# A change to a kernel

A Trainium2 kernel in Tile. Each change is traced through the code before it is run; then its result is given, and at the end why.

## The inputs

From the reference program:

~~~python
kernel_name = 'mk_adj_resnorm_d2_adj_512_bfedf4'
def setup_inputs(seed: int = 0):
    np.random.seed(seed)
    _w = jnp.asarray
    def _rec_inputs():
        import jax
        import jax.numpy as jnp
        _gk = jax.random.key(seed)
        x = -0.0003929 + 0.9999 * jax.random.normal(jax.random.fold_in(_gk, 1), (64, 256, 512), jnp.float32)
        _a = jax.random.bernoulli(jax.random.fold_in(_gk, 2), 0.125, (64, 256, 256))
        _a = jnp.logical_or(_a, jnp.swapaxes(_a, -1, -2))
        _a = jnp.logical_or(_a, jnp.eye(256, dtype=bool))
        _af = _a.astype(jnp.float32)
        _af = _af * jax.random.uniform(jax.random.fold_in(_gk, 3), (64, 256, 256), jnp.float32, 0.05, 1)
        adj = _af
        _nm = jnp.ones((64, 256), dtype=bool)
        nodemask = jnp.where(_nm, 1.0, 0.0).astype(jnp.float32)
        return x, adj, nodemask
    x, adj, nodemask = _rec_inputs()
    def _L0_gnn_setup():
        import jax, jax.numpy as jnp
        import numpy as np
        EPS = 1e-06
        key = jax.random.key(seed)
        k1, k2, k3 = jax.random.split(key, 3)
        B, N, F, O = (8, 4096, 512, 512)
        x = jax.random.normal(k1, (B, N, F), dtype=jnp.float32)
        adj = jax.random.uniform(k2, (B, N, N), dtype=jnp.float32)
        W = jax.random.normal(k3, (O, 2 * F), dtype=jnp.float32) * (1.0 / np.sqrt(2 * F))
        return {'x': x, 'adj': adj, 'W': W}
    _L0_gnn_all = _L0_gnn_setup()
    _L0_gnn_in = {k: v for k, v in _L0_gnn_all.items() if k in ('W', )}
    del _L0_gnn_all
    def _L1_gnn_setup():
        import jax, jax.numpy as jnp
        import numpy as np
        B, N, IN_DIM, ATT_DIM = (2, 8192, 512, 512)
        key = jax.random.key(seed)
        k1, k2, k3, k4 = jax.random.split(key, 4)
        X = jax.random.normal(k1, (B, N, IN_DIM), dtype=jnp.float32)
        adj = jax.random.uniform(k2, (B, N, N), dtype=jnp.float32)
        mask = jnp.ones((B, N), dtype=jnp.float32)
        Wqk = jax.random.normal(k3, (IN_DIM, 2 * ATT_DIM), dtype=jnp.float32) / np.sqrt(IN_DIM)
        Wv = jax.random.normal(k4, (IN_DIM, IN_DIM), dtype=jnp.float32) / np.sqrt(IN_DIM)
        return {'X': X, 'adj': adj, 'mask': mask, 'Wqk': Wqk, 'Wv': Wv}
    _L1_gnn_all = _L1_gnn_setup()
    _L1_gnn_in = {k: v for k, v in _L1_gnn_all.items() if k in ('Wqk', 'Wv', )}
    del _L1_gnn_all
    return {
        "x": x,
        "adj": adj,
        "nodemask": nodemask,
        "L0_gnn_W": _L0_gnn_in["W"],
        "L1_gnn_Wqk": _L1_gnn_in["Wqk"],
        "L1_gnn_Wv": _L1_gnn_in["Wv"],
    }
~~~

## The kernel

This version passes the check below.

~~~python
from collections import deque
from contextlib import ExitStack
import concourse.bass as bass
import concourse.tile as tile
from concourse import mybir
from concourse._compat import with_exitstack
from concourse.masks import make_identity
F32 = mybir.dt.float32
BF16 = mybir.dt.bfloat16
AF = mybir.ActivationFunctionType
OP = mybir.AluOpType
AX = mybir.AxisListType
P = 128
Q = 32
DEG_EPS = 1e-6
LN_EPS = 1e-5
A11, A21, A12, A22 = ((u, v) for u in range(2) for v in range(2))
S1, S2, S3, S4 = range(4)
class Side:
    def __init__(self, pool, name):
        self.pool, self.name = pool, name
        self.a = pool.tile([P, 2, 2, 2, 2, P], F32, name=name)
        self.s = self.i = None
    def open_sums(self):
        self.s = self.pool.tile([P, 2, 4, 2, P], F32, name=self.name + "_s")
        self.i = self.pool.tile([P, 4, 3, P], F32, name=self.name + "_i")
    def block(self, s, ks):
        return self.s[:, ks, s] if isinstance(s, int) else self.a[:, ks, s[0], :, s[1]]
    def chunk(self, s, k, e):
        return self.s[:, k, s, e] if isinstance(s, int) else self.a[:, k, s[0], e, s[1]]
    def first_row(self, k, e):
        return self.a[:, k, :, e, 0]
@with_exitstack
def resnorm_kernel(
    ctx: ExitStack,
    tc: tile.TileContext,
    x: bass.AP,
    x_t: bass.AP,
    adj: bass.AP,
    adj_t: bass.AP,
    mask_t: bass.AP,
    w_t: bass.AP,
    wqk_t: bass.AP,
    wv: bass.AP,
    out: bass.AP,
):
    nc = tc.nc
    B, N, F = x.shape
    A = wqk_t.shape[0] // 2
    NT, NF, NA = N // P, F // P, A // P
    H, HF = NF // 2, F // 2
    NP = B // 2
    assert NT == 2 and NF == 4 and B % 2 == 0
    inv_scale = 1.0 / float(A) ** 0.5
    nc.scalar.preload_act_table_set("natural_log_exp_and_others")
    const = ctx.enter_context(tc.tile_pool(name="const", bufs=1))
    pool = ctx.enter_context(tc.tile_pool(name="pool", bufs=1))
    small = ctx.enter_context(tc.tile_pool(name="small", bufs=4))
    psum = ctx.enter_context(tc.tile_pool(name="psum", bufs=1, space=bass.MemoryType.PSUM))
    dram = ctx.enter_context(tc.tile_pool(name="dram", bufs=2, space=bass.MemoryType.DRAM))
    banks = [[psum.tile([P, F], F32, name=f"bank{2 * n + k}") for k in range(2)] for n in range(4)]
    (adjs, rows, xs, Xs, rdegs, sumsA, sumsM, owns, ys, zs, aggs, vs, x1Ts, scores, columns, rows_d, rows_w,
     probs) = ({} for _ in range(18))
    late_work, spare = deque(), [0.0]
    def tick(us):
        spare[0] = min(spare[0] + us, 1.5)
        while late_work and spare[0] > 0.0:
            cost, work = late_work.popleft()
            spare[0] -= cost
            work()
    def flush():
        while late_work:
            late_work.popleft()[1]()
    def soon(us=0.7):
        spare[0] -= us
    def run(order, **units):
        for name in order.split():
            units[name].pop(0)()
    vector, placed = [None], [None]
    def mm(ps, a, b, start=False):
        i = nc.tensor.matmul(ps, a, b, start=start, stop=True, skip_group_check=True)
        tc.keep_in_program_order(i)
    def first(out, in_):
        return tc.keep_in_program_order(nc.sync.dma_start(out, in_))
    dma = [first]
    def load_adj(j):
        adjs[j] = pool.tile([P, 2, NT, N], F32, name="adj", bufs=2)
        for k in range(2):
            dma[0](adjs[j][:, k], adj_t[2 * j + k].rearrange("(t p) i -> p t i", p=P))
    def load_rows(j):
        rows[j] = pool.tile([P, 2 * NT * F], F32, name="turn")[:, :2 * NT * N].rearrange(
            "p (k t n) -> p k t n", k=2, t=NT)
        for k in range(2):
            dma[0](rows[j][:, k], adj[2 * j + k].rearrange("(t p) j -> p t j", p=P))
    def load_x(j):
        xs[j] = pool.tile([P, 2, NT, F], F32, name="x")
        for k in range(2):
            dma[0](xs[j][:, k], x[2 * j + k].rearrange("(t p) f -> p t f", p=P))
    def load_xT(j):
        Xs[j] = Side(pool, "xT")
        for k in range(2):
            dma[0](Xs[j].a[:, k].rearrange("p h e t n -> p (h e) (t n)"),
                   x_t[2 * j + k].rearrange("(c p) n -> p c n", p=P))
    w0 = const.tile([P, 2 * NF, F], F32, name="w0")
    w1 = const.tile([P, 2 * NF, F], F32, name="w1")
    setup = ExitStack()
    sp = setup.enter_context(tc.tile_pool(name="setup", bufs=1))
    wqk = sp.tile([P, 2 * NA, F], F32, name="wqk")
    for a in range(NA):
        src = wqk_t.rearrange("(h a p) f -> a p h f", p=P, h=2)[a]
        first(wqk.rearrange("p (h a) f -> a p h f", h=2)[a], src)
    w0_of = w_t.rearrange("(k h p) o -> k p h o", p=P, h=H)
    for k in (0, 2):
        first(w0[:, k * H:(k + 1) * H, :], w0_of[k])
    load_xT(0)
    for k in (3, 1):
        first(w0[:, k * H:(k + 1) * H, :], w0_of[k])
    load_adj(0)
    load_rows(0)
    load_x(0)
    mask_sb = const.tile([P, B, NT], F32, name="mask_sb")
    first(mask_sb, mask_t)
    first(w1[:, NF:, :], wv.rearrange("(c p) o -> p c o", p=P))
    dma[0] = nc.sync.dma_start
    ident = const.tile([P, P], F32, name="ident")
    make_identity(nc, ident)
    eps = const.tile([P, 1], F32, name="eps")
    nc.vector.memset(eps, LN_EPS)
    wide = [const.tile([P, Q], F32, name=f"wide{k}") for k in (0, 1)]
    for w in wide:
        nc.vector.memset(w, 0.0)
    ones = const.tile([1, P], BF16, name="ones")
    nc.vector.memset(ones, 1.0)
    def fill(pair):
        for k in range(2):
            mm(pair[k].rearrange("p (a n) -> p a n", n=P), ones,
               ones[:, None, :].to_broadcast([1, F // P, P]), start=True)
    for pair in banks:
        fill(pair)
    def weight_product(c, ps):
        def unit(a):
            def go():
                mm(ps, wqk[:, a, c * P:(c + 1) * P], wqk[:, NA + a, :], start=(a == 0))
                if a == NA - 1:
                    nc.scalar.copy(w1[:, c, :], ps)
                tick(0.85)
            return go
        return [unit(a) for a in range(NA)]
    def weight_sums(w, name):
        b11, b21, b12, b22 = (w[:, k * H:(k + 1) * H, :] for k in range(4))
        t1, t2, t4 = (const.tile([P, H, F], F32, name=f"{name}{k}") for k in (1, 2, 4))
        it = const.tile([P, 3, 3, HF], F32, name=f"{name}i")
        sides = {"B22": b22, "T2": t2, "T3": b12, "T4": t4}
        nc.vector.tensor_sub(t1, b12, b11)
        nc.vector.tensor_sub(t2, b22, t1)
        nc.vector.tensor_sub(b12, b22, b12)
        nc.vector.tensor_sub(t4, b21, t2)
        both = w[:, :NF, :].rearrange("p (h e) f -> p h e f", h=2)
        for b, k in ((both, slice(0, 2)), (t1[:, None], slice(2, 3))):
            c11, c12, c21, c22 = (b[:, :, e, h * HF:(h + 1) * HF] for e in range(2) for h in range(2))
            i1, i2, i4 = (it[:, r, k] for r in range(3))
            nc.vector.tensor_sub(i1, c12, c11)
            nc.vector.tensor_sub(i2, c22, i1)
            nc.vector.tensor_sub(c12, c22, c12)
            nc.vector.tensor_sub(i4, c21, i2)
        for n, (p, b) in enumerate((("P1", b11), ("P2", b21), ("P5", t1))):
            sides[p] = {"B11": b[:, 0, :HF], "B21": b[:, 1, :HF], "B22": b[:, 1, HF:], "T3": b[:, 0, HF:],
                        "T1": it[:, 0, n], "T2": it[:, 1, n], "T4": it[:, 2, n]}
        return sides
    def outer_sums(X, eng, ks=slice(0, 2)):
        if X.s is None:
            X.open_sums()
        a = lambda s: X.block(s, ks)
        eng.tensor_add(a(S1), a(A21), a(A22))
        eng.tensor_sub(a(S2), a(S1), a(A11))
        eng.tensor_sub(a(S3), a(A11), a(A21))
        eng.tensor_sub(a(S4), a(A12), a(S2))
    def inner_sums(X, eng):
        for ks, b in ((slice(0, 2), X.first_row), (slice(2, 3), lambda k, e: X.s[:, k, S1:S1 + 1, e])):
            a11, a12, a21, a22 = (b(k, e) for k in range(2) for e in range(2))
            i = [X.i[:, r, ks] for r in range(4)]
            eng.tensor_add(i[0], a21, a22)
            eng.tensor_sub(i[1], i[0], a11)
            eng.tensor_sub(i[2], a11, a21)
            eng.tensor_sub(i[3], a12, i[1])
    def adj_sums(j):
        a, s = adjs[j], pool.tile([P, 4, 2, P], F32, name="sa", bufs=2)
        a11, a21, a12, a22 = (a[:, :, t, h * P:(h + 1) * P] for t in range(2) for h in range(2))
        nc.gpsimd.tensor_add(s[:, 0], a21, a22)
        nc.gpsimd.tensor_sub(s[:, 1], s[:, 0], a11)
        nc.gpsimd.tensor_sub(s[:, 2], a11, a21)
        nc.gpsimd.tensor_sub(s[:, 3], a12, s[:, 1])
        return {"A11": a11, "A12": a12, "A22": a22, "S1": s[:, 0], "S2": s[:, 1], "S3": s[:, 2], "S4": s[:, 3]}
    def mask_adj(j):
        for k in range(2):
            for t in range(NT):
                nc.scalar.activation(adjs[j][:, k, t], adjs[j][:, k, t], AF.Copy,
                                     scale=mask_sb[:, 2 * j + k, t:t + 1])
    def degrees(j):
        deg = small.tile([P, 2, NT], F32, name="deg")
        r = rows.pop(j)
        for k in range(2):
            for t in range(NT):
                nc.scalar.activation(r[:, k, t], r[:, k, t], AF.Copy, accum_out=deg[:, k, t:t + 1])
        rdegs[j] = small.tile([P, 2, NT], F32, name="rdeg")
        nc.vector.tensor_scalar(rdegs[j], deg, DEG_EPS, None, op0=OP.max)
        nc.vector.reciprocal(rdegs[j], rdegs[j])
    def inner(p, X, sides, w, q, done=lambda fifth: None):
        n, block = {"P1": (0, A11), "P2": (1, A12), "P5": (2, S1)}[p]
        b = sides[p]
        s = lambda r: X.i[:, r, n]
        lo, hi = w[:, :HF], w[:, HF:]
        fifth = small.tile([P, HF], F32, name="fifth", bufs=2)
        def first_two():
            mm(hi, s(0), b["T1"], start=True)
            mm(lo, X.chunk(block, 0, 0), b["B11"])
            nc.scalar.copy(q[0][:, :HF], lo)
            tick(0.85)
        def second():
            mm(lo, s(1), b["T2"])
            nc.scalar.copy(q[0][:, HF:], lo)
            tick(0.43)
        def third():
            mm(lo, s(2), b["T3"])
            nc.scalar.copy(q[1].rearrange("p (h f) -> p h f", h=2),
                           lo[:, None, :].to_broadcast([P, 2, HF]))
            nc.scalar.copy(fifth, hi)
            mm(q[0][:, :HF], X.chunk(block, 0, 1), b["B21"])
            tick(0.85)
        def last_two():
            mm(q[1][:, :HF], X.chunk(block, 1, 1), b["T4"])
            mm(q[0][:, HF:], s(3), b["B22"])
            if p != "P2":
                for k in range(2):
                    nc.vector.tensor_add(q[k][:, HF:], q[k][:, HF:], fifth)
                soon(0.8)
            done(fifth)
            tick(0.85)
        return [first_two, second, third, last_two]
    def add_fifth(to, fifth):
        return nc.vector.tensor_add(to, to, fifth[:, None, :].to_broadcast([P, 2, HF])).ins
    def outer(ps, k, X, slot, b, done=None):
        def unit(e):
            def go():
                mm(ps[k], X.chunk(slot, k, e), b[:, e])
                if e == H - 1 and done:
                    done(k)
                tick(0.85)
            return go
        return [unit(e) for e in range(H)]
    def sums_T(val):
        b11, b12, b21, b22 = (val[:, :, t, h * HF:(h + 1) * HF] for t in range(NT) for h in range(2))
        tv = pool.tile([P, 4, 2, HF], F32, name="tv")
        t1, t2, t3, t4 = (tv[:, r] for r in range(4))
        nc.vector.tensor_sub(t1, b12, b11)
        nc.vector.tensor_sub(t2, b22, t1)
        nc.vector.tensor_sub(t3, b22, b12)
        nc.vector.tensor_sub(t4, b21, t2)
        soon(4.0)
        return {"B11": b11, "B21": b21, "B22": b22, "T1": t1, "T2": t2, "T3": t3, "T4": t4}
    def gather(a, w, dst, u, p5, p2):
        r11, r12, r21, r22 = (dst[:, :, t, h * HF:(h + 1) * HF] for t in range(NT) for h in range(2))
        def twice(ps, s, b, start=True):
            for k in range(2):
                mm(ps[:, k * HF:(k + 1) * HF], a[s][:, k], w[b][:, k], start=start and k == 0)
        def of(ps):
            return ps.rearrange("p (k f) -> p k f", k=2)
        def u1():
            twice(u, "A11", "B11")
            nc.scalar.copy(r11, of(u))
            tick(0.85)
        def g2():
            twice(p2, "A12", "B21")
            nc.vector.tensor_add(r11, of(p2), r11)
            soon()
            tick(0.85)
        def g5():
            twice(p5, "S1", "T1")
            tick(0.85)
        def u2():
            twice(u, "S2", "T2", start=False)
            nc.scalar.copy(r12, of(u))
            tick(0.85)
        def u3():
            twice(u, "S3", "T3", start=False)
            nc.scalar.copy(r22, of(u))
            nc.vector.tensor_add(r22, of(p5), r22)
            soon()
            tick(0.85)
        def g3():
            twice(p5, "S4", "B22", start=False)
            nc.vector.tensor_add(r12, of(p5), r12)
            soon()
            tick(0.85)
        def u4():
            twice(u, "A22", "T4", start=False)
            nc.scalar.copy(r21, of(u))
            tick(0.85)
        return dict(a=[u1], b=[g2], c=[g5], d=[u2], e=[u3], f=[g3], g=[u4])
    def layer_norm(src, mv, n):
        def stats(t):
            st = small.tile([P, 6], F32, name="st")
            nc.vector.bn_stats(st, src[:, t])
            nc.vector.bn_aggr(mv[:, t], st)
        def scale():
            rstd = small.tile([P, n], F32, name="rstd")
            nc.scalar.activation(rstd, mv[:, :, 1], AF.Ln, bias=eps)
            nc.scalar.activation(rstd, rstd, AF.Exp, scale=-0.5)
            shift = small.tile([P, n], F32, name="shift")
            nc.vector.scalar_tensor_tensor(shift, mv[:, :, 0], -1.0, rstd, op0=OP.mult, op1=OP.mult)
            for t in range(n):
                nc.scalar.activation(src[:, t], src[:, t], AF.Identity, bias=shift[:, t:t + 1],
                                     scale=rstd[:, t:t + 1])
        return [(0.8, lambda t=t: stats(t)) for t in range(n)], [(0.2, scale)]
    def norm0(j):
        own, z, rdeg = owns[j], zs.pop(j), rdegs.pop(j)
        x1Ts[j] = Side(pool, "x1T")
        work = []
        def combine(k, t):
            o = own[:, k, t]
            nc.vector.scalar_tensor_tensor(o, z[:, k, t], rdeg[:, k, t:t + 1], o, op0=OP.mult, op1=OP.add)
            nc.vector.scalar_tensor_tensor(o, o, 0.0, xs[j][:, k, t], op0=OP.max, op1=OP.add)
        for k in range(2):
            mv = small.tile([P, NT, 2], F32, name="mv")
            stats, scale = layer_norm(own[:, k], mv, NT)
            for t in range(NT):
                work += [(1.5, lambda k=k, t=t: combine(k, t)), stats[t]]
            work += scale
        if j < NP - 1:
            work.append((0.0, lambda: late_work.extendleft(reversed(transpose_rows(j)))))
        late_work.extend(work)
    def transpose_rows(j):
        sq = pool.tile([P, 2 * NT * F], F32, name="turn").rearrange(
            "p (b k c t q) -> p b k c t q", b=P // Q, k=2, c=NF, t=NT)
        to = x1Ts[j].a.rearrange("f k h e t (a q) -> f (k h e t) a q", q=Q)
        def turn(k, t):
            nc.vector.transpose(sq[:, :, k, :, t].rearrange("p b c q -> p c b q"), owns[j][:, k, t])
        def place():
            for a in range(P // Q):
                for b in range(P // Q):
                    placed[0] = nc.sync.dma_start(
                        to[b * Q:(b + 1) * Q, :, a],
                        sq[a * Q:(a + 1) * Q, b].rearrange("p k c t q -> p (k c t) q")).ins
        return [(0.7, lambda k=k, t=t: turn(k, t)) for k in range(2) for t in range(NT)] + [(0.0, place)]
    def scale_scores(j, to):
        nc.vector.scalar_tensor_tensor(to, scores.pop(j), inv_scale, mask_sb[:, 2 * j:2 * j + 2, :],
                                       op0=OP.mult, op1=OP.mult)
    def send_scores(j):
        w = columns[j] = wide[j % 2]
        scale_scores(j, w[:, :2 * NT].rearrange("p (k t) -> p k t", k=2))
        turned = small.tile([P, Q], F32, name="turned", bufs=2)
        nc.vector.transpose(turned, w)
        soon(0.4)
        d = dram.tile([2 * NT, P], F32, name="d")
        for a in range(P // Q):
            nc.sync.dma_start(d[:, a * Q:(a + 1) * Q], turned[a * Q:a * Q + 2 * NT, :])
        rows_d[j] = d
    def fetch_scores(j):
        row, d = small.tile([P, 2, N], F32, name="row", bufs=1), rows_d.pop(j)
        rows_w[j] = row
        with tc.issue_after(placed[0]):
            nc.sync.dma_start(row, d.rearrange("(k t) p -> k (t p)", k=2).partition_broadcast(P))
    def softmax(j):
        w, row = columns.pop(j), rows_w.pop(j)
        top = small.tile([P, 2], F32, name="top")
        nc.vector.reduce_max(top, row, axis=AX.X, negate=True)
        total = small.tile([P, 2], F32, name="total")
        p = probs[j] = small.tile([P, 2, NT], F32, name="probs", bufs=2)
        for k in range(2):
            nc.scalar.activation(row[:, k], row[:, k], AF.Exp, bias=top[:, k:k + 1],
                                 accum_out=total[:, k:k + 1])
            nc.scalar.activation(p[:, k], w[:, k * NT:(k + 1) * NT], AF.Exp, bias=top[:, k:k + 1])
        nc.vector.reciprocal(total, total)
        nc.vector.tensor_tensor(p, p, total[:, :, None].to_broadcast([P, 2, NT]), op=OP.mult)
    def finish(j):
        v, x1 = vs[j], owns.pop(j)
        work = []
        def add(k, t):
            nc.vector.scalar_tensor_tensor(v[k][:, t], v[k][:, t], probs[j][:, k, t:t + 1], x1[:, k, t],
                                           op0=OP.mult, op1=OP.add)
        def store(k):
            nc.sync.dma_start(out[2 * j + k].rearrange("(t p) f -> p t f", p=P), v[k])
        for k in range(2):
            mv = small.tile([P, NT, 2], F32, name="mv")
            stats, scale = layer_norm(v[k], mv, NT)
            for t in range(NT):
                work += [(0.7, lambda k=k, t=t: add(k, t)), stats[t]]
            work += scale + [(0.0, lambda k=k: store(k))]
        late_work.extend(work)
    def turn_last(X, x1, k, ps):
        for t in range(NT):
            for c in range(NF):
                tc.keep_in_program_order(
                    nc.tensor.transpose(ps[t][:, c * P:(c + 1) * P], x1[:, k, t, c * P:(c + 1) * P], ident))
            copy = nc.scalar.copy if t else nc.vector.tensor_copy
            copy(X.a[:, k, :, :, t].rearrange("p h e m -> p (h e) m"), ps[t].rearrange("p (c m) -> p c m", c=NF))
    def softmax_last(j, k, w, ps):
        wr = ps[0][:1, :N]
        for t in range(NT):
            tc.keep_in_program_order(nc.tensor.transpose(wr[:, t * P:(t + 1) * P], w[:, k, t:t + 1], ident))
        top = small.tile([1, 1], F32, name="top1", bufs=2)
        nc.vector.reduce_max(top, wr, axis=AX.X, negate=True)
        e = small.tile([P, HF], F32, name="fifth", bufs=2)[:1]
        total = small.tile([1, 1], F32, name="total1", bufs=2)
        nc.scalar.activation(e, wr, AF.Exp, bias=top, accum_out=total)
        nc.vector.reciprocal(total, total)
        nc.vector.tensor_scalar(e, e, total, None, op0=OP.mult)
        for t in range(NT):
            tc.keep_in_program_order(
                nc.tensor.transpose(ps[1][:, t:t + 1], e[:, t * P:(t + 1) * P], ident[:1, :1]))
        nc.vector.tensor_copy(probs[j][:, k], ps[1][:, :NT])
    def layer0(j, o, u, y):
        own, yt = owns[j], ys[j]
        def after_p1(fifth):
            for k in range(2):
                nc.scalar.copy(own[:, k, 0], u[k])
        def after_p2(fifth):
            for k in range(2):
                nc.vector.tensor_add(own[:, k, 0], o[k], own[:, k, 0])
            vector[0] = add_fifth(own[:, :, 0, HF:], fifth)
            soon(2.1)
        def after_p6(k):
            nc.scalar.copy(yt[:, k, 0], u[k])
        def after_p7(k):
            nc.scalar.copy(yt[:, k, 1], u[k])
            add = nc.vector.tensor_add(yt[:, k, 1], y[k], yt[:, k, 1])
            if k == 1:
                tc.keep_in_program_order(add)
            vector[0] = add.ins
            soon()
        def after_p4(k):
            nc.scalar.copy(own[:, k, 1], u[k])
        def after_p3(k):
            nc.vector.tensor_add(yt[:, k, 0], y[k], yt[:, k, 0])
            soon()
        return after_p1, after_p2, after_p3, after_p4, None, after_p6, after_p7
    def layer1(j, q, o, u, y):
        v, agg = vs[j], aggs[j]
        sc = scores[j] = small.tile([P, 2, NT], F32, name="scores", bufs=3)
        def dot(a, k, t):
            nc.vector.scalar_tensor_tensor(a, a, 1.0, agg[:, k, t], op0=OP.mult, op1=OP.mult,
                                           accum_out=sc[:, k, t:t + 1])
            soon()
        def after_p1(fifth):
            for k in range(2):
                nc.scalar.copy(q[:, k], u[k])
        def after_p2(fifth):
            for k in range(2):
                nc.vector.tensor_add(q[:, k], o[k], q[:, k])
            add_fifth(q[:, :, HF:], fifth)
            soon(2.1)
        def after_p6(k):
            nc.scalar.copy(v[k][:, 0], u[k])
        def after_p7(k):
            nc.scalar.copy(v[k][:, 1], u[k])
            nc.vector.tensor_add(v[k][:, 1], y[k], v[k][:, 1])
            soon()
        def after_agg():
            for k in range(2):
                dot(q[:, k], k, 0)
        def after_p4(k):
            dot(u[k], k, 1)
        def after_p3(k):
            nc.vector.tensor_add(v[k][:, 0], y[k], v[k][:, 0])
            soon()
        return after_p1, after_p2, after_p3, after_p4, after_agg, after_p6, after_p7
    def pairs(ps, X, slot, b, done):
        return outer(ps, 0, X, slot, b, done) + outer(ps, 1, X, slot, b, done)
    wp = banks[2]
    run("m m m m n n n n", m=weight_product(0, wp[0]), n=weight_product(1, wp[1]))
    W0 = weight_sums(w0, "t0_")
    outer_sums(Xs[0], nc.vector)
    inner_sums(Xs[0], nc.gpsimd)
    sumsA[0] = adj_sums(0)
    degrees(0)
    W1 = None
    pu, py, pf, pw = banks
    open1 = None
    late = None
    for j in range(NP):
        if j == 1:
            setup.close()
            late = ctx.enter_context(tc.tile_pool(name="late", bufs=1))
            W1 = weight_sums(w1, "t1_")
        X = Xs.pop(j)
        owns[j] = pool.tile([P, 2, NT, F], F32, name="own", bufs=3)
        if j > 0:
            load_adj(j)
            sumsA[j] = adj_sums(j)
        u, y, o = pf, pu, py
        if j == 0:
            rest = weight_product(2, py[0]) + weight_product(3, py[1])
            open1 = rest[:6]
        elif j == 1:
            open1 = [lambda: None] * 6
        ys[j] = pool.tile([P, 2, NT, F], F32, name="y")
        a1, a2, a3, a4, _, a6, a7 = layer0(j, o, u, y)
        run("i f i f f i f i", i=inner("P1", X, W0, pw[0], u, a1), f=open1)
        if j > 1:
            send_scores(j - 2)
        p6, p7 = pairs(u, X, S2, W0["T2"], a6), pairs(u, X, S3, W0["T3"], a7)
        run("i f i f p i p i", i=inner("P5", X, W0, pw[1], y), f=open1, p=p6)
        if j > 0:
            flush()
        if j > 1:
            fetch_scores(j - 2)
        if j > 0:
            with tc.issue_after(placed[0]):
                load_x(j)
        if j == 0:
            run("m m", m=rest[6:])
        run("i f i f f i f i", i=inner("P2", X, W0, pw[0], o, a2), f=p6 + p7[:2])
        if j > 0:
            with tc.issue_after(vector[0]):
                outer_sums(x1Ts[j - 1], nc.vector)
                inner_sums(x1Ts[j - 1], nc.gpsimd)
        p4, p3 = pairs(u, X, A22, W0["T4"], a4), pairs(y, X, S4, W0["B22"], a3)
        run("a a b b", a=p7[2:], b=p4)
        if j > 1:
            with tc.issue_after(vector[0]):
                softmax(j - 2)
            soon(1.5)
            finish(j - 2)
        run("c c c c b b", b=p4, c=p3)
        T = sums_T(ys[j])
        if j + 1 < NP:
            load_xT(j + 1)
            load_rows(j + 1)
        zs[j] = pool.tile([P, 2, NT, F], F32, name="z")
        g = gather(sumsA.pop(j), T, zs[j], pw[1], pw[0], o[0])
        if j == 0:
            run("a b c d e f g", **g)
        else:
            u2, o2, y2 = pf, pu, py
            Y = x1Ts.pop(j - 1)
            vs[j - 1] = [late.tile([P, NT, F], F32, name="v", bufs=2) for _ in range(2)]
            aggs[j - 1] = late.tile([P, 2, NT, F], F32, name="agg")
            b1, b2, b3, b4, b5, b6, b7 = layer1(j - 1, ys[j][:, :, 0], o2, u2, y2)
            p2 = inner("P2", Y, W1, o[0], o2, b2)
            h = pairs(u2, Y, S2, W1["T2"], b6)
            run("i a i b i c i d k e h k h g k h f k h", i=inner("P1", Y, W1, o[1], u2, b1), k=p2, h=h, **g)
        flush()
        norm0(j)
        mask_adj(j)
        sumsM[j] = adj_sums(j)
        if j + 1 < NP:
            outer_sums(Xs[j + 1], nc.gpsimd)
            inner_sums(Xs[j + 1], nc.gpsimd)
            degrees(j + 1)
        if j > 0:
            T = sums_T(owns[j - 1])
            g = gather(sumsM.pop(j - 1), T, aggs[j - 1], pw[0], pu[1], pu[0])
            open1 = pairs(u2, Y, A22, W1["T4"], b4) + pairs(y2, Y, S4, W1["B22"], b3)
            run("i a i b i c i d h h e h h g p f p", p=open1, i=inner("P5", Y, W1, pw[1], y2),
                h=pairs(u2, Y, S3, W1["T3"], b7), **g)
            b5()
            pu, pf = pf, pu
    j = NP - 1
    X = x1Ts[j]
    run("f f f f f f", f=open1)
    send_scores(j - 1)
    fetch_scores(j - 1)
    flush()
    T = sums_T(owns[j])
    for k in range(2):
        turn_last(X, owns[j], k, (pf, pw)[k])
        outer_sums(X, nc.vector, slice(k, k + 1))
    inner_sums(X, nc.gpsimd)
    softmax(j - 1)
    finish(j - 1)
    for pair in (pf, pw):
        fill(pair)
    u, o, y = pf, pu, py
    vs[j] = [late.tile([P, NT, F], F32, name="v", bufs=2) for _ in range(2)]
    aggs[j] = late.tile([P, 2, NT, F], F32, name="agg")
    q = pool.tile([P, 2, NT, F], F32, name="y")[:, :, 0]
    b1, b2, b3, b4, b5, b6, b7 = layer1(j, q, o, u, y)
    g = gather(sumsM.pop(j), T, aggs[j], pw[0], o[1], o[0])
    run("i a i b i c i d e f g", i=inner("P1", X, W1, pw[1], u, b1), **g)
    run("i h i h i h i h", i=inner("P5", X, W1, pw[0], y), h=pairs(u, X, S2, W1["T2"], b6))
    run("i h i h i h i h", i=inner("P2", X, W1, pw[1], o, b2), h=pairs(u, X, S3, W1["T3"], b7))
    b5()
    run("h h h h", h=pairs(u, X, A22, W1["T4"], b4))
    w = small.tile([P, 2, NT], F32, name="w", bufs=1)
    scale_scores(j, w)
    run("h h h h", h=pairs(y, X, S4, W1["B22"], b3))
    probs[j] = small.tile([P, 2, NT], F32, name="probs", bufs=2)
    for k in range(2):
        softmax_last(j, k, w, (pw, pu)[k])
    finish(j)
    flush()
def kernel(x, adj, nodemask, L0_gnn_W, L1_gnn_Wqk, L1_gnn_Wv):
    import numpy as np
    import concourse.bacc as bacc
    from concourse.bass_utils import run_bass_kernel_spmd
    B, N, F = x.shape
    nc = bacc.Bacc("TRN2", target_bir_lowering=False, num_devices=1, dynamic_dma_scratch_size=1024)
    given = {
        "x": np.ascontiguousarray(x),
        "x_t": np.ascontiguousarray(np.transpose(x, (0, 2, 1))),
        "adj": np.ascontiguousarray(adj),
        "adj_t": np.ascontiguousarray(np.transpose(adj, (0, 2, 1))),
        "mask_t": np.ascontiguousarray(np.transpose(np.reshape(nodemask, (B, N // P, P)), (2, 0, 1))),
        "w_t": np.ascontiguousarray(np.transpose(L0_gnn_W)),
        "wqk_t": np.ascontiguousarray(np.transpose(L1_gnn_Wqk)),
        "wv": np.ascontiguousarray(L1_gnn_Wv),
    }
    args = [nc.dram_tensor(n, a.shape, mybir.dt.from_np(a.dtype), kind="ExternalInput").ap()
            for n, a in given.items()]
    args.append(nc.dram_tensor("out", (B, N, F), F32, kind="ExternalOutput").ap())
    with tile.TileContext(nc) as tc:
        resnorm_kernel(tc, *args)
    r = run_bass_kernel_spmd(nc, [given], core_ids=[0])
    return r.results[0]["out"]
~~~

## The check

Each version is built for the chip and then run in the instruction-level simulator with its race detector on. The run must end, and the outputs must be finite and agree with the reference within bounds. A version can fail by a data race, a semaphore race, a deadlock, NaN or inf, wrong values, a read of memory that it has not written, or a refusal by the build. The simulator fills memory that was never written with NaN and refuses most reads of bytes that still belong to an earlier tile. Tile gives a tile its slot at its first write; tiles of one tag take their slots in the order in which the code first writes them, while other ready work may be reordered; a deadlock over slots is found when the kernel is built.

## Change 1, to the kernel above

~~~diff
--- before.py
+++ after.py
@@ -76,30 +76,30 @@
     def run(order, **units):
         for name in order.split():
             units[name].pop(0)()
-    vector, placed = [None], [None]
+    vector = [None]
     def mm(ps, a, b, start=False):
         i = nc.tensor.matmul(ps, a, b, start=start, stop=True, skip_group_check=True)
         tc.keep_in_program_order(i)
     def first(out, in_):
         return tc.keep_in_program_order(nc.sync.dma_start(out, in_))
-    dma = [first]
+    send = first
     def load_adj(j):
         adjs[j] = pool.tile([P, 2, NT, N], F32, name="adj", bufs=2)
         for k in range(2):
-            dma[0](adjs[j][:, k], adj_t[2 * j + k].rearrange("(t p) i -> p t i", p=P))
+            first(adjs[j][:, k], adj_t[2 * j + k].rearrange("(t p) i -> p t i", p=P))
     def load_rows(j):
         rows[j] = pool.tile([P, 2 * NT * F], F32, name="turn")[:, :2 * NT * N].rearrange(
             "p (k t n) -> p k t n", k=2, t=NT)
         for k in range(2):
-            dma[0](rows[j][:, k], adj[2 * j + k].rearrange("(t p) j -> p t j", p=P))
+            first(rows[j][:, k], adj[2 * j + k].rearrange("(t p) j -> p t j", p=P))
     def load_x(j):
         xs[j] = pool.tile([P, 2, NT, F], F32, name="x")
         for k in range(2):
-            dma[0](xs[j][:, k], x[2 * j + k].rearrange("(t p) f -> p t f", p=P))
+            first(xs[j][:, k], x[2 * j + k].rearrange("(t p) f -> p t f", p=P))
     def load_xT(j):
         Xs[j] = Side(pool, "xT")
         for k in range(2):
-            dma[0](Xs[j].a[:, k].rearrange("p h e t n -> p (h e) (t n)"),
+            first(Xs[j].a[:, k].rearrange("p h e t n -> p (h e) (t n)"),
                    x_t[2 * j + k].rearrange("(c p) n -> p c n", p=P))
     w0 = const.tile([P, 2 * NF, F], F32, name="w0")
     w1 = const.tile([P, 2 * NF, F], F32, name="w1")
@@ -121,7 +121,6 @@
     mask_sb = const.tile([P, B, NT], F32, name="mask_sb")
     first(mask_sb, mask_t)
     first(w1[:, NF:, :], wv.rearrange("(c p) o -> p c o", p=P))
-    dma[0] = nc.sync.dma_start
     ident = const.tile([P, P], F32, name="ident")
     make_identity(nc, ident)
     eps = const.tile([P, 1], F32, name="eps")
@@ -210,7 +209,7 @@
         b = sides[p]
         s = lambda r: X.i[:, r, n]
         lo, hi = w[:, :HF], w[:, HF:]
-        fifth = small.tile([P, HF], F32, name="fifth", bufs=2)
+        fifth = []
         def first_two():
             mm(hi, s(0), b["T1"], start=True)
             mm(lo, X.chunk(block, 0, 0), b["B11"])
@@ -224,7 +223,8 @@
             mm(lo, s(2), b["T3"])
             nc.scalar.copy(q[1].rearrange("p (h f) -> p h f", h=2),
                            lo[:, None, :].to_broadcast([P, 2, HF]))
-            nc.scalar.copy(fifth, hi)
+            fifth.append(small.tile([P, HF], F32, name="fifth", bufs=3))
+            nc.scalar.copy(fifth[0], hi)
             mm(q[0][:, :HF], X.chunk(block, 0, 1), b["B21"])
             tick(0.85)
         def last_two():
@@ -232,9 +232,9 @@
             mm(q[0][:, HF:], s(3), b["B22"])
             if p != "P2":
                 for k in range(2):
-                    nc.vector.tensor_add(q[k][:, HF:], q[k][:, HF:], fifth)
+                    nc.vector.tensor_add(q[k][:, HF:], q[k][:, HF:], fifth[0])
                 soon(0.8)
-            done(fifth)
+            done(fifth[0])
             tick(0.85)
         return [first_two, second, third, last_two]
     def add_fifth(to, fifth):
@@ -338,9 +338,13 @@
         def place():
             for a in range(P // Q):
                 for b in range(P // Q):
-                    placed[0] = nc.sync.dma_start(
-                        to[b * Q:(b + 1) * Q, :, a],
-                        sq[a * Q:(a + 1) * Q, b].rearrange("p k c t q -> p (k c t) q")).ins
+                    send(to[b * Q:(b + 1) * Q, :, a],
+                         sq[a * Q:(a + 1) * Q, b].rearrange("p k c t q -> p (k c t) q"))
+                if a == 0 and j > 0:
+                    fetch_scores(j - 1)
+            load_x(j + 1)
+            if j + 2 < NP:
+                load_rows(j + 2)
         return [(0.7, lambda k=k, t=t: turn(k, t)) for k in range(2) for t in range(NT)] + [(0.0, place)]
     def scale_scores(j, to):
         nc.vector.scalar_tensor_tensor(to, scores.pop(j), inv_scale, mask_sb[:, 2 * j:2 * j + 2, :],
@@ -351,23 +355,21 @@
         turned = small.tile([P, Q], F32, name="turned", bufs=2)
         nc.vector.transpose(turned, w)
         soon(0.4)
-        d = dram.tile([2 * NT, P], F32, name="d")
-        for a in range(P // Q):
-            nc.sync.dma_start(d[:, a * Q:(a + 1) * Q], turned[a * Q:a * Q + 2 * NT, :])
-        rows_d[j] = d
+        d = rows_d[j] = dram.tile([P, Q], F32, name="d")
+        send(d, turned)
     def fetch_scores(j):
-        row, d = small.tile([P, 2, N], F32, name="row", bufs=1), rows_d.pop(j)
-        rows_w[j] = row
-        with tc.issue_after(placed[0]):
-            nc.sync.dma_start(row, d.rearrange("(k t) p -> k (t p)", k=2).partition_broadcast(P))
+        row = rows_w[j] = small.tile([P, P // Q, 2 * NT * Q], F32, name="row", bufs=1)
+        d = rows_d.pop(j).rearrange("(a c) q -> a c q", c=Q)[:, :2 * NT, :]
+        send(row, d.rearrange("a c q -> a (c q)").partition_broadcast(P))
     def softmax(j):
         w, row = columns.pop(j), rows_w.pop(j)
         top = small.tile([P, 2], F32, name="top")
-        nc.vector.reduce_max(top, row, axis=AX.X, negate=True)
+        rk = row.rearrange("p a (k c) -> p k a c", k=2)
+        vector[0] = nc.vector.reduce_max(top, rk, axis=AX.XY, negate=True).ins
         total = small.tile([P, 2], F32, name="total")
         p = probs[j] = small.tile([P, 2, NT], F32, name="probs", bufs=2)
         for k in range(2):
-            nc.scalar.activation(row[:, k], row[:, k], AF.Exp, bias=top[:, k:k + 1],
+            nc.scalar.activation(rk[:, k], rk[:, k], AF.Exp, bias=top[:, k:k + 1],
                                  accum_out=total[:, k:k + 1])
             nc.scalar.activation(p[:, k], w[:, k * NT:(k + 1) * NT], AF.Exp, bias=top[:, k:k + 1])
         nc.vector.reciprocal(total, total)
@@ -379,7 +381,7 @@
             nc.vector.scalar_tensor_tensor(v[k][:, t], v[k][:, t], probs[j][:, k, t:t + 1], x1[:, k, t],
                                            op0=OP.mult, op1=OP.add)
         def store(k):
-            nc.sync.dma_start(out[2 * j + k].rearrange("(t p) f -> p t f", p=P), v[k])
+            first(out[2 * j + k].rearrange("(t p) f -> p t f", p=P), v[k])
         for k in range(2):
             mv = small.tile([P, NT, 2], F32, name="mv")
             stats, scale = layer_norm(v[k], mv, NT)
@@ -400,7 +402,7 @@
             tc.keep_in_program_order(nc.tensor.transpose(wr[:, t * P:(t + 1) * P], w[:, k, t:t + 1], ident))
         top = small.tile([1, 1], F32, name="top1", bufs=2)
         nc.vector.reduce_max(top, wr, axis=AX.X, negate=True)
-        e = small.tile([P, HF], F32, name="fifth", bufs=2)[:1]
+        e = small.tile([P, HF], F32, name="fifth", bufs=3)[:1]
         total = small.tile([1, 1], F32, name="total1", bufs=2)
         nc.scalar.activation(e, wr, AF.Exp, bias=top, accum_out=total)
         nc.vector.reciprocal(total, total)
@@ -417,15 +419,13 @@
         def after_p2(fifth):
             for k in range(2):
                 nc.vector.tensor_add(own[:, k, 0], o[k], own[:, k, 0])
-            vector[0] = add_fifth(own[:, :, 0, HF:], fifth)
+            add_fifth(own[:, :, 0, HF:], fifth)
             soon(2.1)
         def after_p6(k):
             nc.scalar.copy(yt[:, k, 0], u[k])
         def after_p7(k):
             nc.scalar.copy(yt[:, k, 1], u[k])
             add = nc.vector.tensor_add(yt[:, k, 1], y[k], yt[:, k, 1])
-            if k == 1:
-                tc.keep_in_program_order(add)
             vector[0] = add.ins
             soon()
         def after_p4(k):
@@ -433,7 +433,9 @@
         def after_p3(k):
             nc.vector.tensor_add(yt[:, k, 0], y[k], yt[:, k, 0])
             soon()
-        return after_p1, after_p2, after_p3, after_p4, None, after_p6, after_p7
+        def after_p5(fifth):
+            pass
+        return after_p1, after_p2, after_p3, after_p4, after_p5, after_p6, after_p7
     def layer1(j, q, o, u, y):
         v, agg = vs[j], aggs[j]
         sc = scores[j] = small.tile([P, 2, NT], F32, name="scores", bufs=3)
@@ -453,8 +455,10 @@
             nc.scalar.copy(v[k][:, 0], u[k])
         def after_p7(k):
             nc.scalar.copy(v[k][:, 1], u[k])
-            nc.vector.tensor_add(v[k][:, 1], y[k], v[k][:, 1])
-            soon()
+        def after_p5(fifth):
+            for k in range(2):
+                nc.vector.tensor_add(v[k][:, 1], y[k], v[k][:, 1])
+            soon(1.4)
         def after_agg():
             for k in range(2):
                 dot(q[:, k], k, 0)
@@ -463,7 +467,7 @@
         def after_p3(k):
             nc.vector.tensor_add(v[k][:, 0], y[k], v[k][:, 0])
             soon()
-        return after_p1, after_p2, after_p3, after_p4, after_agg, after_p6, after_p7
+        return after_p1, after_p2, after_p3, after_p4, after_p5, after_p6, after_p7, after_agg
     def pairs(ps, X, slot, b, done):
         return outer(ps, 0, X, slot, b, done) + outer(ps, 1, X, slot, b, done)
     wp = banks[2]
@@ -487,58 +491,55 @@
         if j > 0:
             load_adj(j)
             sumsA[j] = adj_sums(j)
-        u, y, o = pf, pu, py
+        u, y, o = pf, py, pu
+        ys[j] = pool.tile([P, 2, NT, F], F32, name="y")
+        a1, a2, a3, a4, a5, a6, a7 = layer0(j, o, u, y)
+        i = inner("P1", X, W0, pw[0], u, a1)
+        k = inner("P5", X, W0, pw[1], y, a5)
+        m = inner("P2", X, W0, pw[0], o, a2)
+        p, q = pairs(u, X, S2, W0["T2"], a6), pairs(u, X, S3, W0["T3"], a7)
+        r, s = pairs(y, X, S4, W0["B22"], a3), pairs(u, X, A22, W0["T4"], a4)
         if j == 0:
-            rest = weight_product(2, py[0]) + weight_product(3, py[1])
-            open1 = rest[:6]
+            f = weight_product(2, pu[0]) + weight_product(3, pu[1])
+            run("i f k f i f k f i f k i f k f f", i=i, k=k, f=f)
         elif j == 1:
-            open1 = [lambda: None] * 6
-        ys[j] = pool.tile([P, 2, NT, F], F32, name="y")
-        a1, a2, a3, a4, _, a6, a7 = layer0(j, o, u, y)
-        run("i f i f f i f i", i=inner("P1", X, W0, pw[0], u, a1), f=open1)
-        if j > 1:
+            run("i k i k i k i k", i=i, k=k)
+        else:
+            run("i f k f", i=i, k=k, f=open1)
             send_scores(j - 2)
-        p6, p7 = pairs(u, X, S2, W0["T2"], a6), pairs(u, X, S3, W0["T3"], a7)
-        run("i f i f p i p i", i=inner("P5", X, W0, pw[1], y), f=open1, p=p6)
-        if j > 0:
-            flush()
-        if j > 1:
-            fetch_scores(j - 2)
-        if j > 0:
-            with tc.issue_after(placed[0]):
-                load_x(j)
-        if j == 0:
-            run("m m", m=rest[6:])
-        run("i f i f f i f i", i=inner("P2", X, W0, pw[0], o, a2), f=p6 + p7[:2])
-        if j > 0:
-            with tc.issue_after(vector[0]):
-                outer_sums(x1Ts[j - 1], nc.vector)
-                inner_sums(x1Ts[j - 1], nc.gpsimd)
-        p4, p3 = pairs(u, X, A22, W0["T4"], a4), pairs(y, X, S4, W0["B22"], a3)
-        run("a a b b", a=p7[2:], b=p4)
+            run("i f k f i f k i f k", i=i, k=k, f=open1)
+        flush()
+        run("m p p m p p", m=m, p=p)
         if j > 1:
             with tc.issue_after(vector[0]):
                 softmax(j - 2)
             soon(1.5)
             finish(j - 2)
-        run("c c c c b b", b=p4, c=p3)
+        run("m q q q q m", m=m, q=q)
+        if j > 0:
+            with tc.issue_after(vector[0]):
+                outer_sums(x1Ts[j - 1], nc.vector)
+                inner_sums(x1Ts[j - 1], nc.gpsimd)
+            soon(3.4)
+        run("r r r r", r=r)
         T = sums_T(ys[j])
-        if j + 1 < NP:
-            load_xT(j + 1)
-            load_rows(j + 1)
         zs[j] = pool.tile([P, 2, NT, F], F32, name="z")
-        g = gather(sumsA.pop(j), T, zs[j], pw[1], pw[0], o[0])
+        g = gather(sumsA.pop(j), T, zs[j], pw[1], y[1], y[0])
         if j == 0:
-            run("a b c d e f g", **g)
+            run("s s a b s c d s e g f", s=s, **g)
         else:
-            u2, o2, y2 = pf, pu, py
+            u2, o2, y2 = o, pf, y
             Y = x1Ts.pop(j - 1)
             vs[j - 1] = [late.tile([P, NT, F], F32, name="v", bufs=2) for _ in range(2)]
             aggs[j - 1] = late.tile([P, 2, NT, F], F32, name="agg")
-            b1, b2, b3, b4, b5, b6, b7 = layer1(j - 1, ys[j][:, :, 0], o2, u2, y2)
-            p2 = inner("P2", Y, W1, o[0], o2, b2)
-            h = pairs(u2, Y, S2, W1["T2"], b6)
-            run("i a i b i c i d k e h k h g k h f k h", i=inner("P1", Y, W1, o[1], u2, b1), k=p2, h=h, **g)
+            b1, b2, b3, b4, b5, b6, b7, b8 = layer1(j - 1, ys[j][:, :, 0], o2, u2, y2)
+            jj = inner("P1", Y, W1, pw[0], u2, b1)
+            k = inner("P2", Y, W1, pw[0], o2, b2)
+            run("s s j a b s j c d s j e k j g k f", s=s, j=jj, k=k, **g)
+        if j + 1 < NP:
+            load_xT(j + 1)
+            if j == 0:
+                load_rows(1)
         flush()
         norm0(j)
         mask_adj(j)
@@ -549,12 +550,13 @@
             degrees(j + 1)
         if j > 0:
             T = sums_T(owns[j - 1])
-            g = gather(sumsM.pop(j - 1), T, aggs[j - 1], pw[0], pu[1], pu[0])
+            g = gather(sumsM.pop(j - 1), T, aggs[j - 1], pw[0], o2[1], o2[0])
+            h, q = pairs(u2, Y, S2, W1["T2"], b6), pairs(u2, Y, S3, W1["T3"], b7)
+            n = inner("P5", Y, W1, pw[1], y2, b5)
             open1 = pairs(u2, Y, A22, W1["T4"], b4) + pairs(y2, Y, S4, W1["B22"], b3)
-            run("i a i b i c i d h h e h h g p f p", p=open1, i=inner("P5", Y, W1, pw[1], y2),
-                h=pairs(u2, Y, S3, W1["T3"], b7), **g)
-            b5()
-            pu, pf = pf, pu
+            run("k h h n k h h a n b q q d n c e q q n g f p p", k=k, h=h, n=n, q=q, p=open1, **g)
+            b8()
+            py, pu = pu, py
     j = NP - 1
     X = x1Ts[j]
     run("f f f f f f", f=open1)
@@ -574,12 +576,13 @@
     vs[j] = [late.tile([P, NT, F], F32, name="v", bufs=2) for _ in range(2)]
     aggs[j] = late.tile([P, 2, NT, F], F32, name="agg")
     q = pool.tile([P, 2, NT, F], F32, name="y")[:, :, 0]
-    b1, b2, b3, b4, b5, b6, b7 = layer1(j, q, o, u, y)
+    b1, b2, b3, b4, b5, b6, b7, b8 = layer1(j, q, o, u, y)
     g = gather(sumsM.pop(j), T, aggs[j], pw[0], o[1], o[0])
     run("i a i b i c i d e f g", i=inner("P1", X, W1, pw[1], u, b1), **g)
-    run("i h i h i h i h", i=inner("P5", X, W1, pw[0], y), h=pairs(u, X, S2, W1["T2"], b6))
-    run("i h i h i h i h", i=inner("P2", X, W1, pw[1], o, b2), h=pairs(u, X, S3, W1["T3"], b7))
-    b5()
+    h, q = pairs(u, X, S2, W1["T2"], b6), pairs(u, X, S3, W1["T3"], b7)
+    run("m h i h m h i h m q i q m q i q", m=inner("P2", X, W1, pw[1], o, b2), h=h, q=q,
+        i=inner("P5", X, W1, pw[0], y, b5))
+    b8()
     run("h h h h", h=pairs(u, X, A22, W1["T4"], b4))
     w = small.tile([P, 2, NT], F32, name="w", bufs=1)
     scale_scores(j, w)
~~~

### Trace

1. The diff, hunk by hunk.
   - `placed` and `dma` go. Every load uses `first`, and `send = first`, so sync-queue DMAs keep program order.
   - `fifth` (tag bufs 2 to 3) is created in `third()`.
   - `place` now also calls `fetch_scores(j - 1)`, `load_x(j + 1)` and `load_rows(j + 2)`.
   - The DRAM tile `d` becomes [P, Q], and `row` becomes [P, 4, 128].
   - `softmax` reduces over XY and sets `vector[0]`.
   - `after_p7` of layer 1 loses its add, which moves to a new `after_p5` (b5). `after_agg` becomes b8.
   - The loop changes its bank roles (`u, y, o = pf, py, pu`; `u2, o2, y2 = o, pf, y`) and its run strings, and swaps `py, pu`.
   - The tail interleaves P2, P5, S2 and S3 in one string.

2. Can `place` reach `rows_d.pop(j-1)` before `send_scores(j-1)` has filled it?
   - `norm0(j)` queues 2 × (1.5+0.8+1.5+0.8+0.2) = 9.6, then 4 × 0.7 = 2.8 of turns, so `place` needs 12.4 consumed.
   - `spare` is at most 1.5 and `sums_T(owns[j - 1])` takes 4.0, so the start is at most -2.5.
   - The 23-unit run adds 22 × 0.85 + 0.43 = 19.13. It loses 2.1 (P2), 2.2 (P5 with b5), three gather adds at 0.7 and one dot at 0.7, which is 7.1.
   - b8 takes 1.4. The next `run("i f k f")` adds 3.4 less 0.7.
   - The total is at most -2.5 + 12.03 - 1.4 + 2.7 = 10.83, below 12.4. `send_scores` comes first, and the `flush()` after it forces `place` before `softmax`. Closed.

3. Do the ordered DMAs wait on slots released only by later code?
   - "turn" goes rows(j+1), sq(j), rows(j+2). `degrees(j+1)` is traced before any tick that makes sq(j), and the 16 placing DMAs precede `load_rows(j + 2)`.
   - For j=0, `load_rows(1)` is explicit. At j=NP-2=30 the guard `j + 2 < NP` skips the load.
   - The "x" slot is reused after every `combine` of pair j.
   - x1T(j) is first written in `place`, after the two f units that finish A22 on x1T(j-1), since step 2 puts `place` after `send_scores`.
   - xT(j+1) is loaded after all four s units. adj(j) replaces adj(j-2), whose last gather was in trip j-1.
   - Every wait found points backwards in the trace.

4. Scores layout. `turned[32a+c, q]` holds `w[32a+q, c]`, with c = 2k+t. The fetch keeps c in 0..3, giving 4 × 128 per partition, and `rk` splits 128 into k and 64. That is 256 values per k, and max and sum do not depend on their order. The broadcast source repeats, which a DMA source may do.

5. Bank roles in the loop.
   - u=pf carries P1, then p, q, s. y=py carries P5 until `a7` reads it, and r accumulates only afterwards. o=pu is read by `a2` before `j` writes u2=pu.
   - o2=pf is first written by the first `k` of "s s j a b s j c d s j e k j g k f", after the fourth s.
   - P1 and P2 share pw[0]: the P2 start comes after P1's `third` has copied both halves out, and P1's `last_two` does not use w.
   - The Trainium skill's PSUM page says `first_mm` clears bits over the whole bank. Each starting unit here rewrites both halves, so the bits end set. Closed.

6. Does `ys[j][:, :, 0]` survive until it is gathered? b1 overwrites it in the fourth `j`, while `a` (A11 × B11) is the fourth token. Closed. `fifth` is written by `nc.scalar.copy(fifth[0], hi)` in `third`, and `last_two` of the same list reads it, so no empty list is indexed.

7. The moved add. b5 performs `nc.vector.tensor_add(v[k][:, 1], y[k], v[k][:, 1])` for both k, and the bytes it reads come only from b7: `nc.scalar.copy(v[k][:, 1], u[k])`. Is b7 for both k traced before b5 in the loop? The string is "k h h n k h h a n b q q d n c e q q n g f p p". The fourth n, whose `last_two` calls b5, follows the fourth q. Closed for pairs 0 to 30.

8. The same question in the tail: "m h i h m h i h m q i q m q i q".
   - Numbered: m at 1, 5, 9, 13; i at 3, 7, 11, 15; h at 2, 4, 6, 8; q at 10, 12, 14, 16.
   - `i=inner("P5", X, W1, pw[0], y, b5)`, so b5 runs at token 15.
   - `q = pairs(u, X, S3, W1["T3"], b7)` is ordered k0e0, k0e1, k1e0, k1e1. `done(k)` fires when `e == H - 1`: b7(0) at token 12 and b7(1) at token 16.
   - So at token 15 b5 reads `v[0][:, 1]`, which is written, and `v[1][:, 1]`, which is not.

9. Has anything else written `v[1][:, 1]` of pair 31 by then? `vs[j]` is a fresh pair of "v" tiles with bufs=2. b6(1) at token 8 writes only `v[1][:, 0]`, which gives the tile its slot. The slot's earlier holder was a v tile of pair 30, so the bytes of `[:, 1]` still belong to that tile. `finish`, b3 and the layer norm come later. Could reordering save it? Tile tracks dependencies in trace order, so the copy of token 16 is a write after the add's read and write and stays behind it.

10. If the read were allowed, the copy at token 16 would overwrite the sum, and `v[1][:, 1]` of batch 63 would lack P5, a wrong value. The read comes first on every schedule.

11. The rest of the tail: q shadows the `y` tile only after `layer1` has captured it. P5 on pw[0] and P2 on pw[1] follow the gather and P1 that held them. `b8()` follows b2. No other fault was found.

12. Weighing: ordering, slots, banks and layout close in steps 2 to 6. The tail read is certain and precedes the value error. The forecast is a refused read of bytes of `v[1][:, 1]` that the new tile never wrote.

Verdict before the run: it reads memory that it has not written, or goes out of bounds (chance of passing: 3 in 100).

### Result

The version read memory that it had not written, or went out of bounds.

~~~text
RuntimeError: Attempt to read data for sbuf tensor v_11967 (id: 1721) accessed memory that's potentially conflicting with
  - v_11701 (line 533, id: 1685)
~~~

## Trying a fix

Steps 8 and 9 found this fault. `v_11967` (id 1721) is pair 31's `v[1]`, read by b5 at token 15; `v_11701` (line 533, id 1685) is the slot's earlier holder, a pair 30 tile. The repair must trace b7(1) before b5.

~~~diff
--- before.py
+++ after.py
@@ -581,5 +581,5 @@
     run("i a i b i c i d e f g", i=inner("P1", X, W1, pw[1], u, b1), **g)
     h, q = pairs(u, X, S2, W1["T2"], b6), pairs(u, X, S3, W1["T3"], b7)
-    run("m h i h m h i h m q i q m q i q", m=inner("P2", X, W1, pw[1], o, b2), h=h, q=q,
+    run("m h i h m h i h m q i q m q q i", m=inner("P2", X, W1, pw[1], o, b2), h=h, q=q,
         i=inner("P5", X, W1, pw[0], y, b5))
     b8()
~~~

The fourth q is now token 15, so b7(1) writes `v[1][:, 1]` before b5 at token 16 adds P5. Each list still gives four units, and no tile or slot is added. S3 writes u and P5 writes y, so the swapped units share no bank, and S4 reaches y only later. The read came near the end of the trace; what remains is a race or wrong value hidden behind it. Chance of passing: 88 in 100.

The patched version passed the check.

The pass confirms that b7(1) ahead of b5 is enough in the simulator; a chip did not run it. The swap of the last two tokens cures the fault and keeps the moved add and the interleaving of P2, P5, S2 and S3. The last S3 unit now precedes the last P5 unit, and the string no longer alternates at its end. The loop's string, where the fourth n follows the fourth q, needed no mending.

## Why change 1 failed

The rule is the checker's: most reads of bytes that still belong to an earlier tile are refused, this add's among them, even when the reading tile already holds the slot through a write elsewhere. Tile keeps the order of the trace between the add and the copy, so it cannot supply a write that is traced later.

Before the change, each copy in layer 1's `after_p7` was followed at once by its own add.

By the code a chip would be harmed (not run): the later copy overwrites the sum, so batch 63 loses the P5 term in its second 128 rows, `v[1][:, 1]`.

The trace in hindsight. The forecast was right. Step 8 decided it with the token count; step 9 turned it into a refused read, which the message confirms. Two steps are worded too widely, without effect on the forecast. In step 4 the max does not depend on the order, but an fp32 sum can round differently in another order. In step 7 only the bytes of `v[k][:, 1]` come from b7 alone; the add also reads `y[k]`, which P5 has written before its `last_two` calls b5. Recounted for step 2: the 23-unit run gives 19.13, the losses 7.1, the bound 10.83 against 12.4. Step 10's lost P5 term was not run; the patched version does not have it, because both copies precede the add. Its pass agrees, in the simulator, with the closings on score order, slots, layout and banks in steps 2 to 6, though it tests none of them alone.

To carry over. When an add or any other read moves from one callback to another, recount in each hand-written run string, the tail's as well as the loop's, that every unit whose writes the read needs comes before the unit that now calls it, and that a unit that writes those bytes only later, as S4 does y, stays behind it.
